# A change to a kernel

A Trainium2 kernel in raw Bass. Each change is traced through the code before it is run; then its result is given, and at the end why.

## The inputs

From the reference program:

~~~python
kernel_name = 'mk_cond_resid_d4_seqx_r4_663d24'
~~~

The reference program's inputs, by name, type and shape:

~~~text
x: float32 [32, 64, 512]
itok_B_0_7: int32 [32]
fside_8xS_0: float32 [8, 64]
itok_B_0_6: int32 [32]
itok_B_1_198: int32 [32]
L0_cond_weights: float32 [8, 64, 64]
L1_cond_Wg: float32 [512, 2048]
L1_cond_Wu: float32 [512, 2048]
L1_cond_Wd: float32 [2048, 512]
L1_cond_Ag: float32 [8, 512, 16]
L1_cond_Bg: float32 [8, 16, 2048]
L1_cond_Au: float32 [8, 512, 16]
L1_cond_Bu: float32 [8, 16, 2048]
L1_cond_Ad: float32 [8, 2048, 16]
L1_cond_Bd: float32 [8, 16, 512]
L2_cond_W: float32 [512, 512]
L2_cond_A: float32 [8, 16, 512]
L2_cond_Bm: float32 [8, 512, 16]
L2_cond_scalings: float32 [8]
L3_cond_weights: float32 [200, 64, 64]
~~~

## The kernel

This version passes the check below. Parts that the changes do not touch are left out, as marked.

~~~python
import concourse.bass as bass
from concourse import mybir
from contextlib import ExitStack
def conditioned_residual_stack(nc, x, idx_a, bias0, idx_b, idx_c, w0, wg, wu, wd, ag, bg, au, bu, ad, bd,
                               w2, a2, b2, scal2, w3, out):
    f32, r32, i32 = mybir.dt.float32, mybir.dt.float32r, mybir.dt.int32
    u32 = mybir.dt.uint32
    ALU = mybir.AluOpType
    ACT = mybir.ActivationFunctionType
    X = mybir.AxisListType.X
    SAMPLES, POS, FEAT = x.shape
    HIDDEN = wg.shape[1]
    ADAPTERS, _, RANK = ag.shape
    P = 128
    PAIRS = SAMPLES // 2
    GP = 4
    GROUPS = PAIRS // GP
    TOK = GP * P
    KT = FEAT // P
    FT = HIDDEN // P
    SLOTS = ADAPTERS * RANK
    T = GROUPS * FT
# ... lines 23 to 25 left out
    bg_rows = bg.rearrange("n r f -> (n r) f")
    bu_rows = bu.rearrange("n r f -> (n r) f")
    ds, ts = bass.ds, bass.ts
    ctx = ExitStack()
    with ctx:
        def sb(name, shape, dt=f32, stack=ctx):
            return stack.enter_context(nc.sbuf_tensor(name, shape, dt))
        def sem(name):
            return ctx.enter_context(nc.semaphore(name))
        bank = [ctx.enter_context(nc.psum_tensor(f"bank{i}", [P, 512], f32)) for i in range(8)]
        X1 = sb("X1", [P, PAIRS, FEAT])
        ident = sb("ident", [P, P])
        mask1 = sb("mask1", [P, SAMPLES])
        mask2 = sb("mask2", [P, SAMPLES])
        w3raw = sb("w3raw", [P, PAIRS, POS])
        assert GROUPS == 4
        XT = sb("XT", [P, 2, KT, 2 * TOK], r32)
        AGU = sb("AGU", [P, 2, 2, KT, SLOTS], r32)
# ... lines 44 to 86 stand in the diff
        srow = sb("srow", [P, 1], f32, early)
        biasT = sb("biasT", [P, ADAPTERS], f32, early)
        napt = sb("napt", [P, ADAPTERS], i32, early)
# ... lines 90 to 104 stand in the diff
        s_xrest = sem("s_xrest")
        s_xkept = [sem(f"s_xkept{s}") for s in range(2)]
        s_w0first = [sem(f"s_w0first{p}") for p in range(GP)]
        s_w0 = [sem(f"s_w0_{s}") for s in range(2)]
        s_w3 = sem("s_w3")
# ... lines 110 to 115 stand in the diff
        hs = [sb(f"hs{s}", [P, 2, TOK], r32, early) for s in range(2)]
        udc = sb("udc", [P, TOK], f32, early)
        uds = sb("uds", [P, 2, TOK], r32, early)
        psG, psUp, psD, psUd = bank[0], bank[1], bank[2:6], bank[6]
        s_wdh, s_wdl = sem("s_wdh"), sem("s_wdl")
# ... lines 121 to 129 stand in the diff
        TABS = KT + 2
        tab = [(W2T[:, :, n, :], [w2_raw[:, k, n * P:(n + 1) * P] for k in range(KT)]) for n in range(KT)]
        tab.append((A2T.rearrange("p a k f -> p a (k f)"), [a2_raw[:, k * P:(k + 1) * P] for k in range(KT)]))
# ... lines 133 to 135 left out
        s_udm, s_udh, s_udl, s_lb, s_x2 = (sem(n) for n in ("s_udm", "s_udh", "s_udl", "s_lb", "s_x2"))
        x2s = [xh[s].bitcast(f32) for s in range(2)]
        c_x2 = [sem(f"c_x2_{s}") for s in range(2)]
        with nc.Block() as block:
            @block.sync
            def _(sp):
                def load_idx(n, v):
                    sp.dma_start(idx[:, n, :], v.partition_broadcast(P)).then_inc(s_idx[n], 16)
# ... lines 144 to 203 left out
                for s in range(2):
                    sp.wait_ge(s_xkept[s], 16 * PAIRS // 2)
                sp.wait_ge(s_x2, 1)
                sp.wait_ge(s_l0, PAIRS)
                for s in range(2):
                    sp.dma_start(x2s[s][:, :, :], X1[:, 2 * s:2 * s + 2, :]).then_inc(c_x2[s], 16)
            @block.gpsimd
            def _(pool):
# ... lines 212 to 217 stand in the diff
                                        pattern=[[-1, P]], channel_multiplier=1).then_inc(s_ident, 1)
# ... lines 219 to 225 stand in the diff
                    nc.gpsimd.indirect_dma_start(
# ... lines 227 to 237 stand in the diff
                act.dma_start(scal[:, :], scal2.partition_broadcast(P)).then_inc(s_small, 16)
                with nc.allow_non_contiguous_dma(reason="512 values, once"):
                    for s in range(2):
                        act.dma_start(biasT[s * POS:(s + 1) * POS, :], bias0.rearrange("n d -> d n")).then_inc(s_small, 16)
                def x_high(p, s):
                    if not later(p, GP):
                        act.wait_ge(s_xload[p], 16)
                    if later(p, 2):
                        act.wait_ge(s_l0, p - 1)
                    nc.scalar.activation(xh[s][:, 0, :], X1[:, ds(p, 1), :].rearrange("p a t -> p (a t)"), ACT.Copy).then_inc(s_xh, 1)
                def w0_high(p, s, n):
                    if later(p, GP):
                        act.wait_ge(s_w0[s], 16 * (n + 1 - GP // 2))
                    else:
                        act.wait_ge(s_w0first[p], 16)
                    for h in range(2):
                        last = nc.scalar.activation(w0bd[s][h * POS:(h + 1) * POS, 0, h * POS:(h + 1) * POS],
                                                    w0raw[h * POS:(h + 1) * POS, ds(p, 1), :], ACT.Copy)
                    last.then_inc(s_w0h, 1)
                def xt_high(p, col, bank):
# ... lines 258 to 266 stand in the diff
                        act.wait_ge(s_down, t - 1)
                    nc.scalar.activation(wds[s][:, 0, :], stage[s][:, GU:GU + DN], ACT.Copy).then_inc(s_wdh, 1)
                def silu(t, s):
# ... lines 270 to 273 left out
                def hid_high(t, s):
                    act.wait_ge(s_hid, t + 1)
                    if later(t, 2):
                        act.wait_ge(s_down, t - 1)
                    nc.scalar.activation(hs[s][:, 0, :], hid[s][:, :], ACT.Copy).then_inc(s_hh, 1)
# ... lines 279 to 286 stand in the diff
                    if later(g, 1):
# ... lines 288 to 310 stand in the diff
                for p in range(2):
                    w0_high(p, p, 0)
                x_high(2, 0)
# ... lines 314 to 316 left out
                w0_high(3, 1, 1)
                xt_high(1, P, psT[1])
                act.wait_ge(s_tab, 16 * 2 * KT)
# ... lines 320 to 329 stand in the diff
                act.wait_ge(s_xrest, 16 * (GROUPS - 1))
# ... lines 331 to 352 stand in the diff
                silu(T - 1, 1)
                hid_high(T - 1, 1)
                def table_high(n):
                    act.wait_ge(s_tt, n + 1)
                    nc.scalar.activation(tab[n][0][:, 0, :], tab_bank[n][:, :], ACT.Copy).then_inc(s_th, 1)
# ... lines 358 to 363 left out
            def _(dve):
                chain = [0]
                def link(ins):
                    chain[0] += 1
                    ins.then_inc(s_dch, 1)
# ... lines 369 to 375 stand in the diff
                    for h in range(2):
                        rows = slice(h * POS, (h + 1) * POS)
                        shifted = nc.vector.tensor_scalar(
                            offs[rows, j, :], idx[rows, n, :].rearrange("p (q h) -> p q h", h=2)[:, :, h],
# ... lines 380 to 391 stand in the diff
                        sel = idxf[rows, 0, :].rearrange("p (q h) -> p q h", h=2)[:, :, h:h + 1]
                        link(nc.vector.tensor_tensor(beq[rows, :, :], sel.to_broadcast([POS, PAIRS, ADAPTERS]),
                                                     naptf[rows, :].unsqueeze(1).to_broadcast([POS, PAIRS, ADAPTERS]),
                                                     ALU.is_equal))
# ... lines 396 to 406 stand in the diff
                    nc.vector.tensor_tensor(xh[s][:, 1, :], X1[:, ds(p, 1), :].rearrange("p a t -> p (a t)"), xh[s][:, 0, :].bitcast(f32), ALU.subtract)
                    dve.wait_ge(s_w0h, p + 1)
                    for h in range(2):
                        rows = slice(h * POS, (h + 1) * POS)
                        last = nc.vector.tensor_tensor(w0bd[s][rows, 1, rows], w0raw[rows, ds(p, 1), :].rearrange("p a d -> p (a d)"),
                                                       w0bd[s][rows, 0, rows].bitcast(f32), ALU.subtract)
                    last.then_inc(s_xsplit, 1)
                def x1(p, s, n, bank):
                    dve.wait_ge(s_l0, p + 1)
                    if later(p, 2):
                        dve.wait_ge(s_tr, p - 1)
                        dve.wait_ge(s_xkept[s], 16 * n)
                    nc.vector.scalar_tensor_tensor(out=x1s[s][:, :], in0=bank[:, :], scalar=bias[:, ds(p, 1)],
                                                   in1=X1[:, ds(p, 1), :].rearrange("p a t -> p (a t)"),
                                                   op0=ALU.add, op1=ALU.add).then_inc(s_x1, 1)
                def xt_low(p, col, bank):
                    dve.wait_ge(s_xth, p + 1)
# ... lines 424 to 439 stand in the diff
                                            ALU.subtract).then_inc(s_wdl, 1)
                def gated(t, s):
                    dve.wait_ge(s_up, t + 1)
                    dve.wait_ge(s_silu, t + 1)
                    nc.vector.tensor_tensor(hid[s][:, :], psUp[:, :], hid[s][:, :], ALU.mult).then_inc(s_hid, 1)
                def hid_low(t, s):
                    dve.wait_ge(s_hh, t + 1)
                    nc.vector.tensor_tensor(hs[s][:, 1, :], hid[s][:, :], hs[s][:, 0, :].bitcast(f32),
                                            ALU.subtract).then_inc(s_hl, 1)
                def ud_mask(g):
                    dve.wait_ge(s_down, FT * g + FT)
                    nc.vector.tensor_tensor(udc[:, :].rearrange("p (b t) -> p b t", t=POS),
                                            psUd[:, :].rearrange("p (b t) -> p b t", t=POS),
                                            mask1[:, ds(2 * GP * g, 2 * GP)].unsqueeze(2).to_broadcast([P, 2 * GP, POS]),
                                            ALU.mult).then_inc(s_udm, 1)
                    dve.wait_ge(s_udh, g + 1)
                    nc.vector.tensor_tensor(uds[:, 1, :], udc[:, :], uds[:, 0, :].bitcast(f32),
                                            ALU.subtract).then_inc(s_udl, 1)
                def x2(g):
                    dve.wait_ge(s_lb, g + 1)
                    for j in range(GP):
                        dst = X1[:, ds(GP * g + j, 1), :].rearrange("p a f -> p (a f)")
                        last = nc.vector.tensor_tensor(dst, psD[j][:, :], dst, ALU.add)
                    last.then_inc(s_x2, 1)
                def rest(t, s):
# ... lines 465 to 500 stand in the diff
                xt_low(0, 0, psT[0])
                x1(2, 0, 1, psL0[0])
                x_low(3, 1)
                xt_low(1, P, psT[1])
                x1(3, 1, 1, psL0[1])
                dve.wait_ge(s_tabh, 1)
                nc.vector.tensor_tensor(AGU[:, 1, :, :, :], agu_raw[:, :, :, :], AGU[:, 0, :, :, :].bitcast(f32),
# ... lines 508 to 518 stand in the diff
                inner(0, 1, TOK)
                dve.wait_ge(s_tabh, 2)
                nc.vector.tensor_tensor(BDS[:, 1, :], bd_raw[:, :], BDS[:, 0, :].bitcast(f32), ALU.subtract).then_inc(s_tabl, 1)
# ... lines 522 to 529 left out
                def table_low(n):
                    dve.wait_ge(s_th, n + 1)
                    nc.vector.tensor_tensor(tab[n][0][:, 1, :], tab_bank[n][:, :], tab[n][0][:, 0, :].bitcast(f32),
                                            ALU.subtract).then_inc(s_tl, 1)
# ... lines 534 to 540 left out
            def _(pe):
                def layer0(p, s, bank):
                    pe.wait_ge(s_xsplit, p + 1)
# ... lines 544 to 547 left out
                    for n, (a, b) in enumerate(((0, 0), (0, 1), (1, 0))):
                        last = nc.tensor.matmul(bank[:, :], w0bd[s][:, a, :], xh[s][:, b, :], start=(n == 0), stop=(n == 2))
                    last.then_inc(s_l0, 1)
                def transposes(p, s, bank):
                    pe.wait_ge(s_x1, p + 1)
                    if bank is not psA and p >= 2:
                        pe.wait_ge(s_xtl, p - 1)
                    for k in range(KT):
                        last = nc.tensor.transpose(bank[:, k * P:(k + 1) * P], x1s[s][:, k * P:(k + 1) * P], ident[:, :])
                    last.then_inc(s_tr, 1)
                def lora_in(g, c, j, bank):
                    pe.wait_ge(s_xtl, GP * g + GP)
                    if bank is psA and j == 1:
                        pe.wait_ge(s_um, 2 * g + j)
                    for k in range(KT):
                        for n, (a, b) in enumerate(((0, 0), (0, 1), (1, 0))):
# ... lines 564 to 576 stand in the diff
                    if later(t, 1):
                        pe.wait_ge(s_silu, t)
                    half(0, s, c, psG, s_gate)
                def up(t, s, c):
                    if later(t, 1):
                        pe.wait_ge(s_hid, t)
                    half(1, s, c, psUp, s_up)
                def down(t, s, first=False, final=False):
# ... lines 585 to 590 left out
                    for n, (a, b) in enumerate(((0, 0), (0, 1), (1, 0))):
                        last = nc.tensor.matmul(psUd[:, :], wds[s][:, a, FEAT:DN], hs[s][:, b, :],
                                                start=(first and n == 0), stop=(final and n == 2))
                    last.then_inc(s_down, 1)
                def lora_down(g):
                    pe.wait_ge(s_udl, g + 1)
                    for j in range(GP):
                        for n, (a, b) in enumerate(((0, 0), (0, 1), (1, 0))):
                            last = nc.tensor.matmul(psD[j][:, :], uds[:, a, j * P:(j + 1) * P], BDS[:, b, :],
                                                    start=False, stop=(n == 2))
                    last.then_inc(s_lb, 1)
                def inner(t0, c, g=None, cn=None):
                    def plain(i):
                        for s in range(2):
                            t = t0 + 2 * i + s
                            gate(t, s, c)
                            up(t, s, c)
                            down(t - 1, 1 - s)
                    if g is not None:
                        with pe.Fori(1, 1 + GP // 2) as i:
                            for s in range(2):
                                t, p = t0 + 2 * i + s, GP * g + 2 * i + s - 2
                                layer0(p, s, psA)
                                gate(t, s, c)
# ... lines 615 to 631 stand in the diff
                    gate(t0 + 1, 1, c)
                    lora_down(g - 1)
# ... lines 634 to 642 left out
                pe.wait_ge(s_tabl, 1)
                for j in range(2):
# ... lines 645 to 652 stand in the diff
                up(1, 1, 0)
                down(0, 0, first=True)
# ... lines 655 to 661 left out
                pe.wait_ge(s_tab, 16 * (2 * KT + 2 + KT))
                def table(n):
                    for k in range(KT):
                        last = nc.tensor.transpose(tab_bank[n][:, k * P:(k + 1) * P], tab[n][1][k], ident[:, :])
                    last.then_inc(s_tt, 1)
# ... lines 667 to 677 left out
        DUO = 2 * P
# ... lines 679 to 692 left out
        with nc.Block() as block:
            @block.sync
            def _(sp):
# ... lines 696 to 714 left out
                def xt_high(d, s):
                    for q in range(2):
                        act.wait_ge(c_tr, 2 * d + q + 1)
                        if later(d, 2) and q == 0:
                            act.wait_ge(c_l2, 2 * d - 2)
                        nc.scalar.activation(x2t[s][:, 0, :, q * P:(q + 1) * P],
                                             pT[q][:, :].rearrange("p (k t) -> p k t", k=KT), ACT.Copy).then_inc(c_xh, 1)
                def u_high(d):
                    act.wait_ge(c_um, d + 1)
                    if later(d, 1):
                        act.wait_ge(c_l2, 2 * d)
                    nc.scalar.activation(u2s[:, 0, :], u2[:, :], ACT.Copy).then_inc(c_uh, 1)
# ... lines 727 to 756 left out
                def xt_low(d, s):
                    for q in range(2):
                        dve.wait_ge(c_xh, 2 * d + q + 1)
                        nc.vector.tensor_tensor(x2t[s][:, 1, :, q * P:(q + 1) * P],
                                                pT[q][:, :].rearrange("p (k t) -> p k t", k=KT),
                                                x2t[s][:, 0, :, q * P:(q + 1) * P].bitcast(f32), ALU.subtract).then_inc(c_xl, 1)
                def u_mask(d):
                    dve.wait_ge(c_u, d + 1)
                    nc.vector.tensor_tensor(u2[:, :].rearrange("p (b t) -> p b t", t=POS),
                                            pU[:, 0:DUO].rearrange("p (b t) -> p b t", t=POS),
                                            mask2[:, ds(4 * d, 4)].unsqueeze(2).to_broadcast([P, 4, POS]),
                                            ALU.mult).then_inc(c_um, 1)
                    dve.wait_ge(c_uh, d + 1)
                    nc.vector.tensor_tensor(u2s[:, 1, :], u2[:, :], u2s[:, 0, :].bitcast(f32),
                                            ALU.subtract).then_inc(c_ul, 1)
# ... lines 772 to 827 left out
                def lora_in(d, s):
                    pe.wait_ge(c_xl, 2 * d + 2)
                    if later(d, 1):
                        pe.wait_ge(c_um, d)
                    for k in range(KT):
                        for n, (a, b) in enumerate(((0, 0), (0, 1), (1, 0))):
                            last = nc.tensor.matmul(pU[:, 0:DUO], A2T[:, a, k, :], x2t[s][:, b, k, :],
                                                    start=(k == 0 and n == 0), stop=(k == KT - 1 and n == 2))
                    last.then_inc(c_u, 1)
# ... lines 837 to 899 left out
    for i, (shape, dtype) in enumerate(_OUTS):
# ... lines 901 to 905 left out
~~~

## The check

Each version is built for the chip and then run in the instruction-level simulator with its race detector on. The run must end, and the outputs must be finite and agree with the reference within bounds. A version can fail by a data race, a semaphore race, a deadlock, NaN or inf, wrong values, a read of memory that it has not written, or a refusal by the build. The simulator fills memory that was never written with NaN and refuses most reads of bytes that still belong to an earlier tile.

## Change 1, to the kernel above

~~~diff
--- before.py
+++ after.py
@@ -44,43 +44,64 @@
         xh = [sb(f"xh{s}", [P, 2, FEAT], r32) for s in range(2)]
         early = ExitStack()
         ctx.enter_context(early)
-        UT = sb("UT", [P, 2, 2, 2 * TOK], r32, early)
+        UT = sb("UT", [P, 2, 2 * TOK], r32, early)
         ad_raw = sb("ad_raw", [P, FT, SLOTS], f32, early)
         BDS = sb("BDS", [P, 2, FEAT], r32, early)
-        GU = 2 * (KT + 1) * P
+        GU = 2 * KT * P
         DN = FEAT + SLOTS
-        DMAS = 5
+        DMAS = 3
+        DS, DQ = 4, GP // 2
+        HALF = DS * RANK
+        assert 2 * HALF == P
+        NB = 2 * KT + 2 * DQ
+        BSTEPS, RING = 2, 4
+        CHUNKS = T // BSTEPS
         stage = [sb(f"stage{s}", [P, GU + DN], f32, early) for s in range(2)]
-        gu = [sb(f"gu{s}", [P, 2, 2, KT + 1, P], r32, early) for s in range(2)]
+        braw = sb("braw", [P, RING, 2 * DQ, BSTEPS * P], f32, early)
+        gu = [sb(f"gu{s}", [P, 2, NB, P], r32, early) for s in range(2)]
+        s_bload = sem("s_bload")
         s_wload = [sem(f"s_wload{s}") for s in range(2)]
         s_adload = [sem(f"s_adload{s}") for s in range(2)]
         s_guh, s_gul, s_up = sem("s_guh"), sem("s_gul"), sem("s_up")
         def later(n, least):
             return not isinstance(n, int) or n >= least
         def load_weights(eng, f, s):
-            g2 = stage[s][:, 0:GU].rearrange("p (j k f) -> p j k f", j=2, k=KT + 1)
+            g2 = stage[s][:, 0:GU].rearrange("p (j k f) -> p j k f", j=2, k=KT)
             cols = ds(f * P, P)
-            for j, (w, b) in enumerate(((wg, bg_rows), (wu, bu_rows))):
-                eng.dma_start(g2[:, j, 0:KT, :], w.rearrange("(k p) f -> p k f", p=P)[:, :, cols]).then_inc(s_wload[s], 16)
-                eng.dma_start(g2[:, j, KT, :], b[:, cols]).then_inc(s_wload[s], 16)
+            for j, w in enumerate((wg, wu)):
+                eng.dma_start(g2[:, j, :, :], w.rearrange("(k p) f -> p k f", p=P)[:, :, cols]).then_inc(s_wload[s], 16)
             eng.dma_start(stage[s][:, GU:GU + FEAT], wd[cols, :]).then_inc(s_wload[s], 16)
         def load_ad(eng, f, s):
             eng.dma_start(stage[s][:, GU + FEAT:GU + DN], ad_raw[:, ds(f, 1), :]).then_inc(s_adload[s], 16)
-        def gu_high(act, t, s, n):
+        def parts(s, slot):
+            return ((stage[s][:, 0:GU].rearrange("p (n f) -> p n f", f=P), slice(0, 2 * KT)),
+                    (braw[:, ds(slot, 1), :, s * P:(s + 1) * P].rearrange("p a n f -> p (a n) f"), slice(2 * KT, NB)))
+        def gu_high(act, t, s, n, slot):
+            (w, wn), (b, bn) = parts(s, slot)
             act.wait_ge(s_wload[s], 16 * DMAS * (n + 1))
             if later(t, 2):
                 act.wait_ge(s_up, t - 1)
-            nc.scalar.activation(gu[s][:, 0, :, :, :].rearrange("p j k f -> p (j k f)"),
-                                 stage[s][:, 0:GU], ACT.Copy).then_inc(s_guh, 1)
-        def gu_low(dve, t, s):
+            nc.scalar.activation(gu[s][:, 0, wn, :], w, ACT.Copy)
+            act.wait_ge(s_bload, 16 * 2 * DQ * (n + 1))
+            nc.scalar.activation(gu[s][:, 0, bn, :], b, ACT.Copy).then_inc(s_guh, 1)
+        def gu_low(dve, t, s, slot):
             dve.wait_ge(s_guh, t + 1)
-            nc.vector.tensor_tensor(gu[s][:, 1, :, :, :].rearrange("p j k f -> p (j k f)"), stage[s][:, 0:GU],
-                                    gu[s][:, 0, :, :, :].rearrange("p j k f -> p (j k f)").bitcast(f32),
-                                    ALU.subtract).then_inc(s_gul, 1)
+            for src, at in parts(s, slot):
+                last = nc.vector.tensor_tensor(gu[s][:, 1, at, :], src, gu[s][:, 0, at, :].bitcast(f32), ALU.subtract)
+            last.then_inc(s_gul, 1)
         idx = sb("idx", [P, 3, SAMPLES], i32, early)
         idxf = sb("idxf", [P, 3, SAMPLES], f32, early)
-        row_i = sb("row_i", [P, 2], i32, early)
-        row_n = sb("row_n", [P, 1], f32, early)
+        row_i = sb("row_i", [P, 4], i32, early)
+        row_f = sb("row_f", [P, 4], f32, early)
+        rank_i = sb("rank_i", [P, RANK], i32, early)
+        rank_f = sb("rank_f", [P, RANK], f32, early)
+        own = sb("own", [P, DS], f32, early)
+        pick = sb("pick", [P, PAIRS // 2, DS], f32, early)
+        bsum = sb("bsum", [P, PAIRS // 2], f32, early)
+        boffs = sb("boffs", [P, PAIRS // 2], i32, early)
+        slots = sb("slots", [P, SAMPLES, RANK], f32, early)
+        pickT = sb("pickT", [P, DQ, 3 * HALF], r32, early)
+        us = sb("us", [P, 2, TOK], r32, early)
         lane = sb("lane", [P, PAIRS], i32, early)
         offs = sb("offs", [P, 2, PAIRS], i32, early)
         scal = sb("scal", [P, ADAPTERS], f32, early)
@@ -90,15 +111,17 @@
         naptf = sb("naptf", [P, ADAPTERS], f32, early)
         beq = sb("beq", [P, PAIRS, ADAPTERS], f32, early)
         bias = sb("bias", [P, PAIRS], f32, early)
-        agu_raw = sb("agu_raw", [P, 2, KT, SLOTS], f32, early)
+        raws = sb("raws", [P, KT * FEAT], f32, early)
+        agu_raw = raws[:, 0:2 * KT * SLOTS].rearrange("p (j k n) -> p j k n", j=2, k=KT)
+        w0raw = raws[:, 2 * KT * SLOTS:].rearrange("p (a d) -> p a d", d=POS)
+        assert 2 * KT * SLOTS + PAIRS * POS == KT * FEAT and SLOTS * KT == FEAT
         bd_raw = sb("bd_raw", [P, FEAT], f32, early)
-        w0raw = sb("w0raw", [P, PAIRS, POS], f32, early)
         w0bd = [sb(f"w0bd{s}", [P, 2, P], r32, early) for s in range(2)]
         x1s = [sb(f"x1s{s}", [P, FEAT], f32, early) for s in range(2)]
-        ut = [sb(f"ut{j}", [P, TOK], f32, early) for j in range(2)]
         s_idx = [sem(f"s_idx{n}") for n in range(3)]
         s_small, s_tab, s_tab2, s_dch, s_pch = (sem(n) for n in
             ("s_small", "s_tab", "s_tab2", "s_dch", "s_pch"))
+        s_boffs, s_sel = sem("s_boffs"), sem("s_sel")
         s_consts, s_ident, s_offs = sem("s_consts"), sem("s_ident"), sem("s_offs")
         s_zero, s_tabh, s_tabl = sem("s_zero"), sem("s_tabh"), sem("s_tabl")
         s_xload = [sem(f"s_xload{p}") for p in range(GP)]
@@ -110,6 +133,8 @@
         s_xh, s_w0h, s_xsplit, s_l0, s_x1 = sem("s_xh"), sem("s_w0h"), sem("s_xsplit"), sem("s_l0"), sem("s_x1")
         s_tr, s_xth, s_xtl, s_u, s_um, s_uh, s_ul = (sem(n) for n in
             ("s_tr", "s_xth", "s_xtl", "s_u", "s_um", "s_uh", "s_ul"))
+        LORA = 1 + GP // 2
+        assert FT == 4 * RING and LORA + 2 > RING and LORA < RING
         psL0, psT, psU, psA = bank[2:4], bank[4:6], bank[6:8], bank[7]
         wds = [sb(f"wds{s}", [P, 2, DN], r32, early) for s in range(2)]
         hid = [sb(f"hid{s}", [P, TOK], f32, early) for s in range(2)]
@@ -121,9 +146,9 @@
         s_gate, s_silu, s_hid, s_hh, s_hl, s_down = (sem(n) for n in
             ("s_gate", "s_silu", "s_hid", "s_hh", "s_hl", "s_down"))
         s_tt, s_th, s_tl = sem("s_tt"), sem("s_th"), sem("s_tl")
-        w2_raw = sb("w2_raw", [P, KT, FEAT], f32, early)
-        a2_raw = sb("a2_raw", [P, FEAT], f32, early)
-        b2_raw = sb("b2_raw", [P, KT, SLOTS], f32, early)
+        w2_raw = raws[:, :].rearrange("p (k f) -> p k f", k=KT)
+        a2_raw = x1s[0]
+        b2_raw = x1s[1][:, :].rearrange("p (k n) -> p k n", k=KT)
         W2T = XT[:, :, :, 0:FEAT]
         A2T = AGU[:, :, 0, :, :]
         B2T = AGU[:, :, 1, :, :].rearrange("p a k f -> p a (k f)")
@@ -212,6 +237,7 @@
                 nc.gpsimd.iota(row_i[:, 0:1], [[0, 1]], base=0, channel_multiplier=1).then_inc(s_consts, 1)
                 nc.gpsimd.iota(lane[:, :], [[0, PAIRS]], base=0, channel_multiplier=1).then_inc(s_consts, 1)
                 nc.gpsimd.iota(napt[:, :], [[1, ADAPTERS]], base=0, channel_multiplier=0).then_inc(s_consts, 1)
+                nc.gpsimd.iota(rank_i[:, :], [[1, RANK]], base=0, channel_multiplier=0).then_inc(s_consts, 1)
                 nc.gpsimd.memset(ident[:, :], 0.0).then_inc(s_pch, 1)
                 pool.wait_ge(s_pch, 1)
                 nc.gpsimd.affine_select(out=ident[:, :], in_=ident[:, :], compare_op=ALU.not_equal, fill=1.0, base=0,
@@ -219,7 +245,7 @@
                 pool.wait_ge(s_offs, 1)
                 rows0 = w0.rearrange("n c d -> (n c) d")
                 rows3 = w3.rearrange("n c d -> (n c) d")
-                for p in range(PAIRS):
+                def gather_w0(p):
                     s = p % 2
                     if p >= GP + 2:
                         pool.wait_ge(s_w0[s], 16 * (p // 2 - GP // 2))
@@ -227,11 +253,33 @@
                         w0raw[:, p, :], None, rows0,
                         bass.IndirectOffsetOnAxis(offs[:, 0, p:p + 1].bitcast(u32), 0)).then_inc(
                             s_w0first[p] if p < GP else s_w0[s], 16)
+                def gather_b(c):
+                    if c >= RING:
+                        pool.wait_ge(s_gul, BSTEPS * (c - RING + 1))
+                    if c >= 1:
+                        pool.wait_ge(s_bload, 16 * 2 * DQ * c)
+                    g, f = c * BSTEPS // FT, c * BSTEPS % FT
+                    for j, rows in enumerate((bg_rows, bu_rows)):
+                        for q in range(DQ):
+                            nc.gpsimd.indirect_dma_start(
+                                braw[:, c % RING, DQ * j + q, :], None, rows,
+                                bass.IndirectOffsetOnAxis(boffs[:, DQ * g + q:DQ * g + q + 1].bitcast(u32), 0),
+                                element_offset=f * P).then_inc(s_bload, 16)
+                for p in range(GP):
+                    gather_w0(p)
+                pool.wait_ge(s_boffs, 1)
+                gather_b(0)
+                for p in range(GP, PAIRS):
+                    gather_w0(p)
+                for c in range(1, RING):
+                    gather_b(c)
                 pool.wait_ge(s_offs, 2)
                 for p in range(PAIRS):
                     nc.gpsimd.indirect_dma_start(
                         w3raw[:, p, :], None, rows3,
                         bass.IndirectOffsetOnAxis(offs[:, 1, p:p + 1].bitcast(u32), 0)).then_inc(s_w3, 16)
+                for c in range(RING, CHUNKS):
+                    gather_b(c)
                 pool.wait_ge(s_w3, 16 * PAIRS)
             @block.scalar
             def _(act):
@@ -258,9 +306,11 @@
                     act.wait_ge(s_tr, p + 1)
                     nc.scalar.activation(XT[:, 0, :, ds(col, P)],
                                          bank[:, :].rearrange("p (k t) -> p k t", k=KT), ACT.Copy).then_inc(s_xth, 1)
-                def u_high(g, c, j):
-                    act.wait_ge(s_um, 2 * g + j + 1)
-                    nc.scalar.activation(UT[:, j, 0, ds(c, TOK)], ut[j][:, :], ACT.Copy).then_inc(s_uh, 1)
+                def u_high(g, j, bank):
+                    act.wait_ge(s_u, 2 * g + j + 1)
+                    if later(2 * g + j, 1):
+                        act.wait_ge(s_sel, 2 * g + j)
+                    nc.scalar.activation(us[:, 0, :], bank[:, :], ACT.Copy).then_inc(s_uh, 1)
                 def wd_high(t, s, n):
                     act.wait_ge(s_adload[s], 16 * (n + 1))
                     if later(t, 2):
@@ -279,8 +329,8 @@
                 def rest(t, s, n):
                     wd_high(t - 1, 1 - s, n + s - 1)
                     silu(t - 1, 1 - s)
-                def step(t, s, n):
-                    gu_high(act, t, s, n)
+                def step(t, s, n, slot):
+                    gu_high(act, t, s, n, slot)
                     rest(t, s, n)
                 def ud_high(g):
                     act.wait_ge(s_udm, g + 1)
@@ -288,23 +338,32 @@
                         act.wait_ge(s_lb, g)
                     nc.scalar.activation(uds[:, 0, :], udc[:, :], ACT.Copy).then_inc(s_udh, 1)
                 def inner(t0, n0, g=None, cn=None):
-                    def plain(i, s):
-                        step(t0 + 2 * i + s, s, n0 + i)
+                    def plain(i, s, slot):
+                        step(t0 + 2 * i + s, s, n0 + i, slot)
                         hid_high(t0 + 2 * i + s - 1, 1 - s)
-                    if g is not None:
-                        with act.Fori(1, 1 + GP // 2) as i:
+                    if g is None:
+                        with act.Fori(1, RING) as i:
                             for s in range(2):
-                                p = GP * g + 2 * i + s - 2
-                                x_high(p, s)
-                                w0_high(p, s, GP // 2 * g + i - 1)
-                                plain(i, s)
-                                xt_high(p, cn + (2 * i + s - 2) * P, psA)
+                                plain(i, s, i)
+                        with act.Fori(RING, 2 * RING) as i:
+                            for s in range(2):
+                                plain(i, s, i - RING)
+                        return
+                    with act.Fori(1, LORA) as i:
                         for s in range(2):
-                            plain(1 + GP // 2, s)
-                            u_high(g, cn, s)
-                    with act.Fori(1 if g is None else 2 + GP // 2, FT // 2) as i:
+                            p = GP * g + 2 * i + s - 2
+                            x_high(p, s)
+                            w0_high(p, s, GP // 2 * g + i - 1)
+                            plain(i, s, i)
+                            xt_high(p, cn + (2 * i + s - 2) * P, psA)
+                    for j in range(2):
                         for s in range(2):
-                            plain(i, s)
+                            plain(LORA + j, s, (LORA + j) % RING)
+                            if s == 0:
+                                u_high(g, j, psA)
+                    with act.Fori(LORA + 2, 2 * RING) as i:
+                        for s in range(2):
+                            plain(i, s, i - RING)
                 act.wait_ge(s_zero, 2)
                 for p in range(2):
                     x_high(p, p)
@@ -320,10 +379,10 @@
                 nc.scalar.activation(AGU[:, 0, :, :, :], agu_raw[:, :, :, :], ACT.Copy).then_inc(s_tabh, 1)
                 for p in range(2, GP):
                     xt_high(p, p * P, psT[p % 2])
-                gu_high(act, 0, 0, 0)
-                for j in range(2):
-                    u_high(0, 0, j)
-                gu_high(act, 1, 1, 0)
+                u_high(0, 0, psU[0])
+                gu_high(act, 0, 0, 0, 0)
+                u_high(0, 1, psU[1])
+                gu_high(act, 1, 1, 0, 0)
                 wd_high(0, 0, 0)
                 silu(0, 0)
                 hid_high(0, 0)
@@ -331,22 +390,26 @@
                 inner(0, 0, 1, TOK)
                 act.wait_ge(s_tab2, 16 * (ADAPTERS + 1))
                 nc.scalar.activation(BDS[:, 0, :], bd_raw[:, :], ACT.Copy).then_inc(s_tabh, 1)
-                for raw, src in ((w2_raw, w2.rearrange("(k p) f -> p k f", p=P)), (a2_raw, a2.rearrange("n r f -> (n r) f"))):
-                    act.dma_start(raw[tuple(slice(None) for _ in raw.shape)], src).then_inc(s_tab, 16)
-                for k in range(KT):
-                    act.dma_start(b2_raw[:, k, :].rearrange("p (n r) -> p n r", n=ADAPTERS),
-                                  b2[:, k * P:(k + 1) * P, :].rearrange("n p r -> p n r")).then_inc(s_tab, 16)
                 def turn(g):
                     t0, n0 = FT * g, FT // 2 * g
-                    step(t0, 0, n0)
+                    step(t0, 0, n0, 0)
                     hid_high(t0 - 1, 1)
-                    gu_high(act, t0 + 1, 1, n0)
+                    gu_high(act, t0 + 1, 1, n0, 0)
                     ud_high(g - 1)
                     rest(t0 + 1, 1, n0)
                     hid_high(t0, 0)
                 with act.Fori(1, GROUPS - 1) as g:
                     turn(g)
                     inner(FT * g, FT // 2 * g, g + 1, (g - 1) * TOK)
+                act.wait_ge(s_xsplit, PAIRS)
+                act.wait_ge(s_tr, PAIRS)
+                for s in range(2):
+                    act.wait_ge(s_xkept[s], 16 * PAIRS // 2)
+                for raw, src in ((w2_raw, w2.rearrange("(k p) f -> p k f", p=P)), (a2_raw, a2.rearrange("n r f -> (n r) f"))):
+                    act.dma_start(raw[tuple(slice(None) for _ in raw.shape)], src).then_inc(s_tab, 16)
+                for k in range(KT):
+                    act.dma_start(b2_raw[:, k, :].rearrange("p (n r) -> p n r", n=ADAPTERS),
+                                  b2[:, k * P:(k + 1) * P, :].rearrange("n p r -> p n r")).then_inc(s_tab, 16)
                 turn(GROUPS - 1)
                 inner(FT * (GROUPS - 1), FT // 2 * (GROUPS - 1))
                 wd_high(T - 1, 1, T // 2 - 1)
@@ -369,7 +432,7 @@
                     dve.wait_ge(s_dch, chain[0])
                 for s in range(2):
                     nc.vector.memset(w0bd[s][:, :, :].bitcast(f32), 0.0).then_inc(s_zero, 1)
-                dve.wait_ge(s_consts, 3)
+                dve.wait_ge(s_consts, 4)
                 link(nc.vector.tensor_scalar(lane[:, :], lane[:, :], POS - 1, None, ALU.bitwise_and))
                 def offsets(j, n):
                     dve.wait_ge(s_idx[n], 16)
@@ -380,12 +443,35 @@
                             POS.bit_length() - 1, None, ALU.logical_shift_left)
                     link(shifted)
                     nc.vector.tensor_tensor(offs[:, j, :], offs[:, j, :], lane[:, :], ALU.add).then_inc(s_offs, 1)
+                def rows_of_ranks():
+                    link(nc.vector.tensor_scalar(row_i[:, 1:2], row_i[:, 0:1], RANK.bit_length() - 1, None, ALU.logical_shift_right))
+                    nc.vector.tensor_scalar(row_i[:, 2:3], row_i[:, 0:1], RANK - 1, None, ALU.bitwise_and)
+                    link(nc.vector.tensor_scalar(row_i[:, 3:4], row_i[:, 1:2], DS - 1, None, ALU.bitwise_and))
+                    nc.vector.tensor_copy(row_f[:, :], row_i[:, :])
+                    nc.vector.tensor_copy(rank_f[:, :], rank_i[:, :])
+                    link(nc.vector.tensor_copy(naptf[:, :], napt[:, :]))
+                    nc.vector.memset(pickT[:, :, :].bitcast(f32), 0.0)
+                    link(nc.vector.tensor_scalar(own[:, :], naptf[:, 0:DS], row_f[:, 3:4], None, ALU.is_equal))
+                def gather_rows():
+                    link(nc.vector.tensor_copy(idxf[:, 0, :], idx[:, 0, :]))
+                    link(nc.vector.tensor_tensor(pick[:, :, :], idxf[:, 0, :].rearrange("p (d n) -> p d n", n=DS),
+                                                 own[:, :].unsqueeze(1).to_broadcast([P, PAIRS // 2, DS]), ALU.mult))
+                    link(nc.vector.tensor_reduce(bsum[:, :], pick[:, :, :], X, ALU.add))
+                    link(nc.vector.tensor_scalar(bsum[:, :], bsum[:, :], float(RANK), row_f[:, 2:3], ALU.mult, ALU.add))
+                    nc.vector.tensor_copy(boffs[:, :], bsum[:, :]).then_inc(s_boffs, 1)
+                def slot_table():
+                    nc.vector.scalar_tensor_tensor(out=slots[:, :, :],
+                                                   in0=idxf[:, 0, :].unsqueeze(2).to_broadcast([P, SAMPLES, RANK]),
+                                                   scalar=float(RANK),
+                                                   in1=rank_f[:, :].unsqueeze(1).to_broadcast([P, SAMPLES, RANK]),
+                                                   op0=ALU.mult, op1=ALU.add)
+                def pick_slots(g):
+                    nc.vector.tensor_scalar(pickT[:, :, HALF:2 * HALF],
+                                            slots[:, ds(2 * GP * g, 2 * GP), :].rearrange("p (q n) r -> p q (n r)", q=DQ),
+                                            row_f[:, 0:1], None, ALU.is_equal)
                 def bias_and_masks():
                     dve.wait_ge(s_idx[1], 16)
-                    link(nc.vector.tensor_scalar(row_i[:, 1:2], row_i[:, 0:1], RANK.bit_length() - 1, None, ALU.logical_shift_right))
-                    nc.vector.tensor_copy(row_n[:, :], row_i[:, 1:2])
-                    nc.vector.tensor_copy(idxf[:, :, :], idx[:, :, :])
-                    link(nc.vector.tensor_copy(naptf[:, :], napt[:, :]))
+                    link(nc.vector.tensor_copy(idxf[:, 1, :], idx[:, 1, :]))
                     dve.wait_ge(s_small, 16 * 3)
                     for h in range(2):
                         rows = slice(h * POS, (h + 1) * POS)
@@ -396,11 +482,11 @@
                     link(nc.vector.tensor_tensor(beq[:, :, :], beq[:, :, :],
                                                  biasT[:, :].unsqueeze(1).to_broadcast([P, PAIRS, ADAPTERS]), ALU.mult))
                     link(nc.vector.tensor_reduce(bias[:, :], beq[:, :, :], X, ALU.add))
-                    link(nc.vector.tensor_scalar(naptf[:, :], naptf[:, :], row_n[:, 0:1], None, ALU.is_equal))
+                    link(nc.vector.tensor_scalar(naptf[:, :], naptf[:, :], row_f[:, 1:2], None, ALU.is_equal))
                     link(nc.vector.tensor_tensor(naptf[:, :], naptf[:, :], scal[:, :], ALU.mult))
                     link(nc.vector.tensor_reduce(srow[:, :], naptf[:, :], X, ALU.add))
-                    nc.vector.tensor_scalar(mask1[:, :], idxf[:, 0, :], row_n[:, 0:1], None, ALU.is_equal)
-                    link(nc.vector.tensor_scalar(mask2[:, :], idxf[:, 1, :], row_n[:, 0:1], srow[:, 0:1],
+                    nc.vector.tensor_scalar(mask1[:, :], idxf[:, 0, :], row_f[:, 1:2], None, ALU.is_equal)
+                    link(nc.vector.tensor_scalar(mask2[:, :], idxf[:, 1, :], row_f[:, 1:2], srow[:, 0:1],
                                                  ALU.is_equal, ALU.mult))
                 def x_low(p, s):
                     dve.wait_ge(s_xh, p + 1)
@@ -424,16 +510,16 @@
                     nc.vector.tensor_tensor(XT[:, 1, :, ds(col, P)],
                                             bank[:, :].rearrange("p (k t) -> p k t", k=KT),
                                             XT[:, 0, :, ds(col, P)].bitcast(f32), ALU.subtract).then_inc(s_xtl, 1)
-                def u_mask(g, j, bank):
-                    dve.wait_ge(s_u, 2 * g + j + 1)
-                    nc.vector.tensor_tensor(ut[j][:, :].rearrange("p (b t) -> p b t", t=POS),
-                                            bank[:, :].rearrange("p (b t) -> p b t", t=POS),
-                                            mask1[:, ds(2 * GP * g, 2 * GP)].unsqueeze(2).to_broadcast([P, 2 * GP, POS]),
+                def u_low(g, j, bank):
+                    dve.wait_ge(s_uh, 2 * g + j + 1)
+                    nc.vector.tensor_tensor(us[:, 1, :], bank[:, :], us[:, 0, :].bitcast(f32),
+                                            ALU.subtract).then_inc(s_ul, 1)
+                def u_own(g, j, c, bank):
+                    dve.wait_ge(s_sel, 2 * g + j + 1)
+                    nc.vector.tensor_tensor(UT[:, j, ds(c, TOK)].rearrange("p (q n t) -> p q n t", q=DQ, n=DS),
+                                            bank[:, :].rearrange("p (q n t) -> p q n t", q=DQ, n=DS),
+                                            own[:, :].unsqueeze(1).unsqueeze(3).to_broadcast([P, DQ, DS, POS]),
                                             ALU.mult).then_inc(s_um, 1)
-                def u_low(g, c, j):
-                    dve.wait_ge(s_uh, 2 * g + j + 1)
-                    nc.vector.tensor_tensor(UT[:, j, 1, ds(c, TOK)], ut[j][:, :],
-                                            UT[:, j, 0, ds(c, TOK)].bitcast(f32), ALU.subtract).then_inc(s_ul, 1)
                 def wd_low(t, s):
                     dve.wait_ge(s_wdh, t + 1)
                     nc.vector.tensor_tensor(wds[s][:, 1, :], stage[s][:, GU:GU + DN], wds[s][:, 0, :].bitcast(f32),
@@ -465,36 +551,50 @@
                     wd_low(t - 1, 1 - s)
                     gated(t - 1, 1 - s)
                     hid_low(t - 1, 1 - s)
-                def step(t, s):
-                    gu_low(dve, t, s)
+                def step(t, s, slot):
+                    gu_low(dve, t, s, slot)
                     rest(t, s)
                 def inner(t0, g=None, cn=None):
-                    if g is not None:
-                        with dve.Fori(1, 1 + GP // 2) as i:
+                    def plain(i, s, slot):
+                        step(t0 + 2 * i + s, s, slot)
+                    if g is None:
+                        with dve.Fori(1, RING) as i:
                             for s in range(2):
-                                p = GP * g + 2 * i + s - 2
-                                x_low(p, s)
-                                step(t0 + 2 * i + s, s)
-                                x1(p, s, GP // 2 * g + i - 1, psA)
-                                xt_low(p, cn + (2 * i + s - 2) * P, psA)
+                                plain(i, s, i)
+                        with dve.Fori(RING, 2 * RING) as i:
+                            for s in range(2):
+                                plain(i, s, i - RING)
+                        return
+                    with dve.Fori(1, LORA) as i:
                         for s in range(2):
-                            step(t0 + GP + 2 + s, s)
-                            u_mask(g, s, psA)
-                            u_low(g, cn, s)
-                    with dve.Fori(1 if g is None else 2 + GP // 2, FT // 2) as i:
+                            p = GP * g + 2 * i + s - 2
+                            x_low(p, s)
+                            plain(i, s, i)
+                            x1(p, s, GP // 2 * g + i - 1, psA)
+                            xt_low(p, cn + (2 * i + s - 2) * P, psA)
+                    pick_slots(g)
+                    for j in range(2):
+                        plain(LORA + j, 0, (LORA + j) % RING)
+                        u_low(g, j, psA)
+                        plain(LORA + j, 1, (LORA + j) % RING)
+                        u_own(g, j, cn, psA)
+                    with dve.Fori(LORA + 2, 2 * RING) as i:
                         for s in range(2):
-                            step(t0 + 2 * i + s, s)
+                            plain(i, s, i - RING)
                 def turn(g):
-                    step(FT * g, 0)
-                    gu_low(dve, FT * g + 1, 1)
+                    step(FT * g, 0, 0)
+                    gu_low(dve, FT * g + 1, 1, 0)
                     ud_mask(g - 1)
                     rest(FT * g + 1, 1)
                     x2(g - 1)
+                rows_of_ranks()
                 offsets(0, 0)
+                gather_rows()
                 x_low(0, 0)
                 x_low(1, 1)
                 offsets(1, 2)
                 bias_and_masks()
+                slot_table()
                 x1(0, 0, 0, psL0[0])
                 x1(1, 1, 0, psL0[1])
                 x_low(2, 0)
@@ -508,11 +608,13 @@
                                         ALU.subtract).then_inc(s_tabl, 1)
                 for p in range(2, GP):
                     xt_low(p, p * P, psT[p % 2])
-                gu_low(dve, 0, 0)
-                for j in range(2):
-                    u_mask(0, j, psU[j])
-                    u_low(0, 0, j)
-                gu_low(dve, 1, 1)
+                pick_slots(0)
+                u_low(0, 0, psU[0])
+                gu_low(dve, 0, 0, 0)
+                u_low(0, 1, psU[1])
+                u_own(0, 0, 0, psU[0])
+                u_own(0, 1, 0, psU[1])
+                gu_low(dve, 1, 1, 0)
                 wd_low(0, 0)
                 gated(0, 0)
                 hid_low(0, 0)
@@ -564,13 +666,27 @@
                             last = nc.tensor.matmul(bank[:, :], AGU[:, a, j, k, :], XT[:, b, k, ds(c, TOK)],
                                                     start=(k == 0 and n == 0), stop=(k == KT - 1 and n == 2))
                     last.then_inc(s_u, 1)
+                def select(g, j, bank):
+                    pe.wait_ge(s_ul, 2 * g + j + 1)
+                    for q in range(DQ):
+                        cols = slice(q * TOK // DQ, (q + 1) * TOK // DQ)
+                        for a in range(2):
+                            last = nc.tensor.matmul(bank[:, cols], pickT[:, q, (1 - a) * HALF:(1 - a) * HALF + P],
+                                                    us[:, a, cols], start=(a == 0), stop=(a == 1))
+                    last.then_inc(s_sel, 1)
                 def half(j, s, c, psum, done, ks=range(KT + 1)):
                     for k in ks:
-                        for n, (a, b) in enumerate(((0, 0), (0, 1), (1, 0))):
-                            src = XT[:, b, k, ds(c, TOK)] if k < KT else UT[:, j, b, ds(c, TOK)]
-                            last = nc.tensor.matmul(psum[:, :], gu[s][:, a, j, k, :], src,
-                                                    start=(k == 0 and n == 0), stop=(k == KT and n == 2))
-                    if KT in ks:
+                        if k < KT:
+                            for n, (a, b) in enumerate(((0, 0), (0, 1), (1, 0))):
+                                nc.tensor.matmul(psum[:, :], gu[s][:, a, KT * j + k, :], XT[:, b, k, ds(c, TOK)],
+                                                 start=(k == 0 and n == 0), stop=False)
+                            continue
+                        for q in range(DQ):
+                            for a in range(2):
+                                last = nc.tensor.matmul(psum[:, q * TOK // DQ:(q + 1) * TOK // DQ],
+                                                        gu[s][:, a, 2 * KT + DQ * j + q, :],
+                                                        UT[:, j, ds(c + q * (TOK // DQ), TOK // DQ)],
+                                                        start=False, stop=(a == 1))
                         last.then_inc(done, 1)
                 def gate(t, s, c):
                     pe.wait_ge(s_gul, t + 1)
@@ -615,17 +731,21 @@
                                 transposes(p, s, psA)
                                 up(t, s, c)
                                 down(t - 1, 1 - s)
-                        for s in range(2):
-                            t = t0 + GP + 2 + s
-                            lora_in(g, cn, s, psA)
-                            gate(t, s, c)
-                            up(t, s, c)
-                            down(t - 1, 1 - s)
-                    with pe.Fori(1 if g is None else 2 + GP // 2, FT // 2) as i:
+                        for j in range(2):
+                            for s in range(2):
+                                t = t0 + 2 * (LORA + j) + s
+                                if s == 0:
+                                    lora_in(g, cn, j, psA)
+                                else:
+                                    select(g, j, psA)
+                                gate(t, s, c)
+                                up(t, s, c)
+                                down(t - 1, 1 - s)
+                    with pe.Fori(1 if g is None else LORA + 2, FT // 2) as i:
                         plain(i)
                 def turn(g, c):
                     t0 = FT * g
-                    pe.wait_ge(s_ul, 2 * g + 2)
+                    pe.wait_ge(s_um, 2 * g + 2)
                     gate(t0, 0, c)
                     down(t0 - 1, 1, final=True)
                     up(t0, 0, c)
@@ -645,8 +765,10 @@
                     lora_in(0, 0, j, psU[j])
                 pe.wait_ge(s_gul, 1)
                 half(0, 0, 0, psG, s_gate, range(KT))
+                select(0, 0, psU[0])
                 half(1, 0, 0, psUp, s_up, range(KT))
-                pe.wait_ge(s_ul, 2)
+                select(0, 1, psU[1])
+                pe.wait_ge(s_um, 2)
                 half(0, 0, 0, psG, s_gate, [KT])
                 half(1, 0, 0, psUp, s_up, [KT])
                 gate(1, 1, 0)
~~~

### Trace

1. The diff, hunk by hunk.
   - Buffers: `UT` loses its hi/lo axis; `GU` and `DMAS` shrink; `braw`, `us`, `pickT`, `slots`, `row_f` and others are added; `gu` has `NB` tiles. `gu_high`/`gu_low` take two sources.
   - Aliases: `agu_raw`, `w0raw` and `w2_raw` share `raws`; `a2_raw` and `b2_raw` become `x1s[0]` and `x1s[1]`.
   - Semaphores added: `s_bload`, `s_boffs`, `s_sel`. `s_um` moves from `u_mask` to `u_own`.
   - Pool: one more iota; `gather_b` fills a ring of 4.
   - ACT: `u_high` copies the bank into `us`; `inner` is re-split; the table DMAs move after the group loop.
   - DVE: `rows_of_ranks`, `gather_rows`, `slot_table`, `pick_slots`, `u_low`, `u_own`.
   - PE: `select`, a new tail of `half`, new `inner`, `turn` and prologue.

2. Sizes. `2 * HALF == P` with `DS` = 4 gives RANK 16 and HALF 64. `FT == 4 * RING` gives FT 16. The `raws` assert with SLOTS·KT = FEAT gives KT 4, FEAT 512 and SLOTS 128. PAIRS is 16, T 64, CHUNKS 32, NB 12. Main growth is `braw` 16384, `gu` 4096, `us` 4096, `slots` 2048 and `pickT` 1536 bytes. Main savings are `UT` 8192, `ut` 4096, the old table raws 12288 and `stage` 2048. The net is about 2 KiB, which is small growth.

3. Does the ring hand out the right chunk? `gather_b(c)` writes slot `c % 4` after `s_gul` reaches 2(c-3). For c = 4 that is 2, so steps 0 and 1 are split. ACT waits `16 * 2 * DQ * (n + 1)`, which is 64 for n = 0 and 2048 for n = 31. The Pool queue waits 64·c before issuing chunk c, so only one chunk's four DMAs are in flight and the count is exact. Slots in `inner` are 1, 2, then 3 and 0, then 1 to 3; with n0 = 8g these equal n mod 4. The ring holds.

4. Are the new small tables written before they are read? Each dependent pair in `rows_of_ranks` and `gather_rows` is separated by a `link`, which waits on `s_dch`. `iota(rank_i)` is covered by `dve.wait_ge(s_consts, 4)`. `slots` is written before `x1(0, ...)` increments `s_x1`. DVE later waits on `s_xth`, which follows from `s_x1` through PE and ACT, before `pick_slots(0)` reads it. No unwritten byte is found here.

5. Is the arithmetic right? `pickT` at offset HALF puts the selected hi part in rows 0 to 63; offset 0 puts the lo part in rows 64 to 127. `own` keeps the row's sample, and `half` multiplies hi and lo of b with both. In `select`, each q starts and finishes before the next; by the Trainium skill's PSUM page a starting matmul clears bits, not data, so the finished columns stay. The values agree with the old product.

6. Do the table aliases race? ACT waits `s_xsplit` 16, `s_tr` 16 and both `s_xkept` at 128 before the DMAs. That covers the `w0raw` readers, the transposes and the X1 stores. The `agu_raw` readers come earlier on ACT and DVE, and the `s_xsplit` wait covers them too: DVE's reader stands before its last `x_low`, and DVE had waited on `s_tabh` for ACT's.

7. Steady state of LoRA, group g. PE order is `lora_in(g, cn, 0, psA)`, gate, up, down, `select(g, 0)`, gate, up, down, `lora_in(g, cn, 1, psA)`. The last one waits `s_um` 2g + 1, which `u_own(g, 0)` gives after `s_sel` 2g + 1. `select(g, 0)` stands before it on PE, so no cycle arises in `inner`.

8. Prologue, where the order differs. PE runs `lora_in(0, 0, j, psU[j])` for j = 0, 1, then `pe.wait_ge(s_gul, 1)`, `half(0, ...)`, `select(0, 0, psU[0])`. Is either `lora_in` held by `s_um`? The unchanged guard reads `if bank is psA and j == 1: pe.wait_ge(s_um, 2 * g + j)`. The banks are set by `psL0, psT, psU, psA = bank[2:4], bank[4:6], bank[6:8], bank[7]`. A slice of a list holds the same objects, so `psU[1]` is `bank[7]`, which is `psA`. For g = 0, j = 1 the guard is true and PE waits for `s_um` ≥ 1.

9. Who raises `s_um` to 1? Before the change it was `u_mask(0, 0, psU[0])`, which waited only on `s_u` 1, given by `lora_in` j = 0, and followed `gu_low(dve, 0, 0)`; PE could go on. Now the only increment in the printed lines is in `u_own`, whose first call `u_own(0, 0, 0, psU[0])` begins with `dve.wait_ge(s_sel, 1)`. The only increment of `s_sel` is in `select`, whose first call is behind the held `lora_in` in PE's program.

10. Can the others go round it? PE has completed `lora_in` j = 0, so `s_u` = 1. ACT does `u_high(0, 0)`, giving `s_uh` 1, then `gu_high` 0, then `u_high(0, 1)`, which waits `s_u` 2 and `s_sel` 1: neither comes. DVE does `u_low(0, 0)` (`s_ul` 1) and `gu_low` 0 (`s_gul` 1), then `u_low(0, 1)` waits `s_uh` 2. PE waits `s_um` 1 with `s_um` at 0. All three stand still; Pool stops once the ring is full and `s_gul` stays at 1. The overview page of the Trainium skill states that each engine has its own instruction stream and that engines synchronise only by semaphores, so nothing else releases PE.

11. Weighing. The ring, selection, aliases and the loops in `inner` close. The prologue cycle is certain on every schedule: `lora_in` j = 1 waits on `s_um`, which waits on `select`, which stands behind that `lora_in`. No earlier failure was found in the printed lines. The forecast is a hang in the prologue, before any gated step finishes.

Verdict before the run: it deadlocks (chance of passing: 3 in 100).

### Result

The version deadlocked.

~~~text
DeadlockException: Deadlock detected!
simulate(): machine quiescent with 46 timeline(s) still parked — deadlock:
  core 0 I-1057: parked on SemWait { wait: SyncWait { sync_type: semaphore, id: 146, ant_name: Some("s_u"), wait_mode: sem_ge_imm, wait_value: Some(2), wait_reg: None }, receive_overhead_ns: 4 }
  core 0 I-2054: parked on SemWait { wait: SyncWait { sync_type: semaphore, id: 148, ant_name: Some("s_uh"), wait_mode: sem_ge_imm, wait_value: Some(2), wait_reg: None }, receive_overhead_ns: 7 }
  core 0 I-2927: parked on SemWait { wait: SyncWait { sync_type: semaphore, id: 147, ant_name: Some("s_um"), wait_mode: sem_ge_imm, wait_value: Some(1), wait_reg: None }, receive_overhead_ns: 29 }
[cut]
~~~

## Why change 1 failed

Another version passed the same check. Against the failing version:

~~~diff
--- before.py
+++ after.py
@@ -659,7 +659,7 @@
                     last.then_inc(s_tr, 1)
                 def lora_in(g, c, j, bank):
                     pe.wait_ge(s_xtl, GP * g + GP)
-                    if bank is psA and j == 1:
+                    if later(g, 1) and j == 1:
                         pe.wait_ge(s_um, 2 * g + j)
                     for k in range(KT):
                         for n, (a, b) in enumerate(((0, 0), (0, 1), (1, 0))):
@@ -686,7 +686,7 @@
                                 last = nc.tensor.matmul(psum[:, q * TOK // DQ:(q + 1) * TOK // DQ],
                                                         gu[s][:, a, 2 * KT + DQ * j + q, :],
                                                         UT[:, j, ds(c + q * (TOK // DQ), TOK // DQ)],
-                                                        start=False, stop=(a == 1))
+                                                        start=False, stop=(q == DQ - 1 and a == 1))
                         last.then_inc(done, 1)
                 def gate(t, s, c):
                     pe.wait_ge(s_gul, t + 1)
~~~

The rule comes from the code: `psL0, psT, psU, psA = bank[2:4], bank[4:6], bank[6:8], bank[7]` makes `psU[1]` the same object as `psA`. In the prologue, `lora_in(0, 0, 1, psU[1])` therefore passes `if bank is psA and j == 1:` and waits for `s_um` ≥ 2·0+1 = 1.

The guard is unchanged and also stands in the original kernel. There, `u_mask(0, 0, psU[0])` raised `s_um` after waiting only on `s_u` ≥ 1, which the j = 0 `lora_in` had given. Change 1 moves that increment into `u_own`, behind `s_sel` ≥ 1. `s_sel` comes from `select`, placed after the held `lora_in` in the PE program.

The three printed waits match: `s_um` 1 is PE, `s_u` 2 is ACT in `u_high(0, 1, psU[1])`, and `s_uh` 2 is DVE in `u_low(0, 1, psU[1])`. The message names no engines, but each wait fits one printed line.

The repair replaces the test with `later(g, 1) and j == 1`. This is a cure: group 0 uses `psU[0]` and `psU[1]`, two different banks, so its second product need not await the first's consumer. Later groups reuse `psA` for both and keep the wait. The second hunk leaves `stop` set only on the last matmul of `half`; it touches no semaphore, so it plays no part in this deadlock, and no run shown tells whether the version passes without it.

A chip would hang too: the Trainium skill's architecture page says engines synchronise only through semaphores, and none here would rise. That run is not run.

The trace in hindsight. The forecast was right. Steps 8 to 10 decided it: the alias of `psU[1]` and `psA`, the moved `s_um` increment, and the circle through `select`, with the same three waits as the message prints. Recounted: `s_um` 2·0+1 = 1; the ring's first `s_gul` wait 2·(4−3) = 2; `s_bload` 64 to 2048; space 28160 bytes of main growth against 26624 saved, a net of 1536 before small tables. Step 6 rests partly on left-out lines, since the sync-queue stores that raise `s_xkept` are not printed. The result settles the prologue cycle; because the version stopped there, the closings in steps 3 and 5 to 7 were not fully tested by this run.

To carry over. When a change moves a semaphore's increment to a later stage, find every existing wait on that semaphore, resolve any buffer-identity guard through its aliases (here `bank[6:8]` and `bank[7]`), and check in the prologue that the new increment does not depend on instructions queued behind the wait.
